# A change to a kernel

A Trainium2 kernel in raw Bass. Each change is traced through the code before it is run; then its result is given, and at the end why.

## The inputs

From the reference program:

~~~python
kernel_name = 'mk_xattn_ffn_d4_seqx_r8_f9d2dc'
~~~

The reference program's inputs, by name, type and shape:

~~~text
x: float32 [16, 128, 256]
ctx_2048: float32 [16, 128, 256]
fside_S2_0: float32 [128]
mask_SxS2_bc0: bool [128, 128]
mask_BxS2_bk0: bool [16, 128]
L0_xattn_Wq: float32 [256, 256]
L0_xattn_bq: float32 [256]
L0_xattn_Wk: float32 [64, 256]
L0_xattn_bk: float32 [64]
L0_xattn_Wv: float32 [64, 256]
L0_xattn_bv: float32 [64]
L0_xattn_Wo: float32 [256, 256]
L0_xattn_bo: float32 [256]
L0_ffn_w_gate: float32 [1024, 256]
L0_ffn_w_up: float32 [1024, 256]
L0_ffn_w_down: float32 [256, 1024]
L1_xattn_k: float32 [16, 256]
L1_ffn_w_norm: float32 [256]
L1_ffn_w_router: float32 [256, 32]
L1_ffn_w_gate: float32 [32, 256, 176]
L1_ffn_w_up: float32 [32, 256, 176]
L1_ffn_w_down: float32 [32, 176, 256]
L1_ffn_sw_gate: float32 [256, 704]
L1_ffn_sw_up: float32 [256, 704]
L1_ffn_sw_down: float32 [704, 256]
L1_ffn_w_shared_gate: float32 [256, 1]
L2_xattn_Wq: float32 [256, 256]
L2_xattn_Wk: float32 [64, 256]
L2_xattn_Wv: float32 [64, 256]
L2_xattn_Wfc: float32 [256, 256]
L2_xattn_bfc: float32 [256]
L2_ffn_Wr: float32 [16, 256]
L2_ffn_bias: float32 [16]
L2_ffn_Wg: float32 [16, 256, 128]
L2_ffn_Wu: float32 [16, 256, 128]
L2_ffn_Wd: float32 [16, 128, 256]
L2_ffn_sWg: float32 [256, 128]
L2_ffn_sWu: float32 [256, 128]
L2_ffn_sWd: float32 [128, 256]
L3_ffn_gate_kernel: float32 [256, 8]
L3_ffn_wi_0: float32 [8, 256, 256]
L3_ffn_wi_1: float32 [8, 256, 256]
L3_ffn_wo: float32 [8, 256, 256]
~~~

## The kernel

This version passes the check below. Parts that the changes do not touch are left out, as marked.

~~~python
import itertools
from contextlib import ExitStack, contextmanager
import numpy as np
import concourse.bass as bass
from concourse import mybir
P = 128
B = 16
T = B * P
D = 256
KC = D // P
H, HD = 32, 8
G = 8
# ... lines 13 to 63 left out
def after(t, n):
    return not isinstance(t, int) or t >= n
# ... lines 66 to 237 left out
def load_ahead(core, sp, b):
# ... lines 239 to 242 left out
    elif b == 3:
        sp.dma_start(core.had[:, :], core.dram["had"]).then_inc(core.had_in, 16)
        sp.dma_start(core.skip[:, :], core.dram["skip"].rearrange("(p a) -> p a", a=1)).then_inc(core.conv_in, 16)
    elif b < 4 + KC:
        sp.dma_start(core.ctxT[:, b - 4, :, :], core.dram["ctxT"][:, :, b - 4, :].rearrange("b p t -> p b t"))\
          .then_inc(core.conv_in, 16)
    elif b < 8:
# ... lines 250 to 254 left out
    core.experts[name] = (core.sb(f"{name}_w_gu_all", [P, E * KC * 2 * FE], F32, ctx),
                          core.sb(f"{name}_w_d_all", [FCH, E * (FE // FCH) * D], F32, ctx))
# ... lines 257 to 263 left out
def gqa_attention(core, name, w, masked):
    nc, dram = core.nc, core.dram
    with core.stage() as st:
# ... lines 267 to 302 left out
        (w_in, const_done, mask_done, xn_done, xnT_put, xnT_done, q_put, q_done, kv_put, kv_done, k_out,
         k_spread, v_put, v_done, s_put, max_done, exp_done, t_put, t_done_v, t_done_a, pv_put, o_done, r_put, attn_done,
         a_put, a_done, y_put, y_read, rstd_done) = (sem(n) for n in (
             "w_in", "const_done", "mask_done", "xn_done", "xnT_put", "xnT_done", "q_put", "q_done",
             "kv_put", "kv_done", "k_out", "k_spread", "v_put", "v_done", "s_put", "max_done", "exp_done", "t_put",
             "t_done_v", "t_done_a", "pv_put", "o_done", "r_put", "attn_done", "a_put", "a_done", "y_put", "y_read",
# ... lines 309 to 321 left out
        def wait_copied(eng, b, c, j):
            on_dve, on_act = copies(b, c, j)
            if (c, j) in by_act:
                eng.wait_ge(t_done_a, on_act)
            else:
                eng.wait_ge(t_done_v, on_dve)
# ... lines 328 to 377 left out
        def _(pool):
# ... lines 379 to 399 left out
            def quantise(step):
                if step == 0:
                    pool.wait_ge(scale_done, 1)
                n, part = step // 3, step % 3
# ... lines 404 to 407 left out
                elif part == 1:
# ... lines 409 to 411 left out
            if masked:
                pool.wait_ge(masks_done, 2)
                for b in range(B):
# ... lines 415 to 418 left out
                    for step in range(2 * b - 18, 2 * b - 16):
                        if 0 <= step < 9:
                            quantise(step)
# ... lines 422 to 424 left out
        def _(dve):
# ... lines 426 to 442 left out
            def find_max(b, c, j):
                n = b * G + 4 * c + j
                dve.wait_ge(s_put, n + 1)
                dve.tensor_reduce(neg_max[:, j, :], ps_s[j][:, :].rearrange("p (r k) -> p r k", r=R),
                                  AX.X, ALU.max, negate=True).then_inc(max_done, 1)
            def copy_probT(b, c, j):
                if (c, j) in by_act:
                    return
                dve.wait_ge(t_put, b * G + 4 * c + j + 1)
                if after(b, 1) and j == 0:
                    dve.wait_ge(pv_put, b * 2 + c - 1)
                dve.tensor_copy(probT[4 * c + j][:, :], ps_t[j % 2][:, :]).then_inc(t_done_v, 1)
            def weigh(b, u):
                dve.wait_ge(r_put, b + 1)
                o = ps_o[:, :].rearrange("p (h e) -> p h e", h=H)
                dve.reciprocal(recip[:, :], o[:, :, HD])
                dve.drain()
                dve.tensor_tensor(attn[u][:, :].rearrange("p (h d) -> p h d", h=H), o[:, :, 0:HD],
                                  recip[:, :].unsqueeze(2).broadcast_to([P, H, HD]), ALU.mult).then_inc(attn_done, 1)
# ... lines 462 to 481 left out
            def batch(b, u):
                if ahead(b, 2):
                    xn_of(b + 2)
                find_max(b, 0, 0)
                find_max(b, 0, 1)
                if after(b, 3):
                    take_y(b - 3)
                find_max(b, 0, 2)
                if after(b, 2):
                    weigh(b - 2, u)
                find_max(b, 0, 3)
                if masked and isinstance(b, int) and b == 0:
                    rows_from(FIRST, 10)
                if after(b, 1):
                    copy_probT(b - 1, 1, 0)
                    copy_probT(b - 1, 1, 1)
# ... lines 498 to 501 left out
                if after(b, 1):
                    copy_probT(b - 1, 1, 2)
                find_max(b, 1, 0)
                if after(b, 2):
                    copy_attnT(b - 2)
                find_max(b, 1, 1)
                if after(b, 1):
                    copy_probT(b - 1, 1, 3)
                find_max(b, 1, 2)
                copy_probT(b, 0, 0)
                find_max(b, 1, 3)
# ... lines 513 to 515 left out
                copy_probT(b, 0, 1)
                copy_probT(b, 0, 2)
                copy_probT(b, 0, 3)
                if masked and isinstance(b, int):
                    if 2 <= b <= 4:
                        sum_weights(b - 2, 1)
                    elif b == 6:
                        mean_weights()
                    elif b == 7:
# ... lines 525 to 533 left out
            weigh(B - 2, 0)
            copy_probT(B - 1, 1, 0)
            copy_probT(B - 1, 1, 1)
            add_to_x(B - 3)
            copy_attnT(B - 2)
            copy_probT(B - 1, 1, 2)
            copy_probT(B - 1, 1, 3)
            take_y(B - 2)
            add_to_x(B - 2)
            weigh(B - 1, 1)
# ... lines 544 to 549 left out
        def _(act):
# ... lines 551 to 583 left out
            def exps(b, c):
                for j in range(4):
                    n = b * G + 4 * c + j
                    act.wait_ge(max_done, n + 1)
                    if after(b, 1):
                        act.wait_ge(t_put, n - 7)
# ... lines 590 to 593 left out
            def copy_probT(b, c, j):
                if (c, j) not in by_act:
                    return
                act.wait_ge(t_put, b * G + 4 * c + j + 1)
                if after(b, 1):
                    act.wait_ge(pv_put, b * 2 + c - 1)
                act.activation(probT[4 * c + j][:, :], ps_t[j % 2][:, :], ACT.Copy).then_inc(t_done_a, 1)
            def copy_o(b):
                act.wait_ge(pv_put, b * 2 + 2)
                if after(b, 1):
                    act.wait_ge(r_put, b)
                act.activation(o_sb[:, :], ps_o[:, :], ACT.Copy).then_inc(o_done, 1)
            def batch(b, u):
# ... lines 607 to 610 left out
                if after(b, 1):
                    copy_probT(b - 1, 1, 1)
                exps(b, 1)
                if after(b, 1):
                    copy_o(b - 1)
# ... lines 616 to 618 left out
                copy_probT(b, 0, 3)
# ... lines 620 to 628 left out
            copy_probT(B - 1, 1, 1)
            copy_o(B - 1)
        @block.tensor
        def _(pe):
            def turn_xn(b):
# ... lines 634 to 636 left out
                elif b >= 2:
                    pe.wait_ge(v_done, b - 1)
                elif b:
# ... lines 640 to 680 left out
            def turn_prob(b, c, j):
                pe.wait_ge(exp_done, b * G + 4 * c + j + 1)
                if j >= 2:
                    wait_copied(pe, b, c, j - 2)
                elif c:
                    wait_copied(pe, b, 0, j + 2)
                elif after(b, 1):
                    wait_copied(pe, b - 1, 1, j + 2)
                for r in range(R):
                    last = pe.transpose(ps_t[j % 2][:, r * P:r * P + P], prob[4 * c + j][:, r * P:r * P + P],
                                        core.ident[:, :])
                last.then_inc(t_put, 1)
            def weigh_values(b, c, u):
                on_dve, on_act = copies(b, c, 3)
                pe.wait_ge(t_done_v, on_dve)
                if by_act:
                    pe.wait_ge(t_done_a, on_act)
# ... lines 698 to 705 left out
            def turn_o(b):
                pe.wait_ge(o_done, b + 1)
                for r in range(R):
                    last = pe.transpose(ps_o[:, r * P:r * P + P], o_sb[:, r * P:r * P + P], core.ident[:, :])
                last.then_inc(r_put, 1)
# ... lines 711 to 727 left out
            def batch(b, u):
# ... lines 729 to 731 left out
                if after(b, 2):
                    turn_o(b - 2)
                if after(b, 1):
                    turn_prob(b - 1, 1, 0)
                    turn_prob(b - 1, 1, 1)
# ... lines 737 to 742 left out
                    weigh_values(b - 1, 0, 1 - u)
                masks(b, 1, u, 2)
                if after(b, 1):
                    turn_prob(b - 1, 1, 2)
                masks(b, 1, u, 3)
                scores(b, 1, u)
                if after(b, 2):
                    turn_attn(b - 2, u)
                if after(b, 1):
                    turn_prob(b - 1, 1, 3)
                turn_prob(b, 0, 0)
                if ahead(b, 1):
                    masks(b + 1, 0, 1 - u, 0)
                if ahead(b, 2):
                    turn_xn(b + 2)
                    project_kv(b + 2, u)
                turn_prob(b, 0, 1)
                if ahead(b, 1):
                    masks(b + 1, 0, 1 - u, 1)
                if after(b, 1):
                    weigh_values(b - 1, 1, 1 - u)
                if ahead(b, 1):
                    masks(b + 1, 0, 1 - u, 2)
                turn_prob(b, 0, 2)
                turn_prob(b, 0, 3)
                if ahead(b, 1):
                    masks(b + 1, 0, 1 - u, 3)
            pe.wait_ge(w_in, 16 * n_loads)
            if not masked:
                project_kv(0, 0)
            turn_xn(0)
            project_q(0)
            turn_xn(1)
            project_kv(1, 1)
            for j in range(4):
                masks(0, 0, 0, j)
            over_tiles(pe, batch, lead=4)
            project_out(B - 3)
            turn_o(B - 2)
            turn_prob(B - 1, 1, 0)
            turn_prob(B - 1, 1, 1)
            weigh_values(B - 1, 0, 1)
            turn_attn(B - 2, 0)
            turn_prob(B - 1, 1, 2)
            turn_prob(B - 1, 1, 3)
            project_out(B - 2)
            weigh_values(B - 1, 1, 1)
            turn_o(B - 1)
            turn_attn(B - 1, 1)
            project_out(B - 1)
def channel_attention(core, name):
    nc, dram = core.nc, core.dram
    CH, CD = 8, 16
    with core.stage() as st:
        def sb(n, shape, dt=F32):
            return core.sb(f"{name}_{n}", shape, dt, st)
        def sem(n):
            return core.sem(f"{name}_{n}", st)
        ctxT = [sb(f"ctxT{u}", [P, KC, P]) for u in range(2)]
        ctx = [sb(f"ctx{u}", [P, D]) for u in range(2)]
        xn, shift = [sb(f"xn{u}", [P, D]) for u in range(2)], sb("shift", [P, B])
        six, mean_var, eps_pair = sb("six", [P, 6]), sb("mean_var", [P, 2]), sb("eps_pair", [P, 2])
        got_all, weight, from_slot = (core.carried[n] for n in ("got", "weight", "from_slot"))
        K = 2
        got = [got_all[:, r * K * D:(r + 1) * K * D].rearrange("p (k d) -> p k d", k=K) for r in range(RING)]
        q_head = [sb(f"q_head{u}", [P, 2, D]) for u in range(2)]
        v_aug = [sb(f"v_aug{u}", [P, KC, CH, 32]) for u in range(2)]
        neg_max = sb("neg_max", [P, 4, 2])
        prob = [sb(f"prob{s}", [P, W4]) for s in range(8)]
        probT = [sb(f"probT{s}", [P, W4]) for s in range(8)]
        o_sb = [sb(f"o_sb{c}", [P, D]) for c in range(2)]
        recip = sb("recip", [P, 2, 4])
        attn = [sb(f"attn{u}", [P, 2, P]) for u in range(2)]
        ps_s = [core.ps(f"{name}_ps_s{s}", [P, W4], F32, st) for s in range(4)]
        ps_t = [core.ps(f"{name}_ps_t{s}", [P, W4], F32, st) for s in range(2)]
        ps_o = core.ps(f"{name}_ps_o", [P, D], F32, st)
        ps_out = core.ps(f"{name}_ps_out", [P, D], F32, st)
        (const_done, combined, var_done, q_spread, v_done, s_put, max_done, exp_done, t_put, t_done_v, t_done_a, pv_put, o_done,
         r_put, attn_done, a_put, x_done) = (sem(n) for n in (
             "const_done", "combined", "var_done", "q_spread", "v_done", "s_put", "max_done", "exp_done", "t_put",
# ... lines 823 to 828 stand in the diff
        def _(sp):
            def load_ctx(b, u):
                sp.dma_start(ctxT[u][:, :, :], dram["ctxT"][bass.ds(b, 1)].rearrange("a p c t -> p (a c) t"))\
                  .then_inc(ctx_in[u], 16)
                sp.dma_start(ctx[u][:, :], dram["ctx"][bass.ds(b, 1)].rearrange("a p d -> p (a d)"))\
                  .then_inc(ctx_in[u], 16)
            load_ctx(0, 0)
            load_ctx(1, 1)
            with sp.Fori(0, (B - 2) // 2) as i:
                for u in range(2):
                    sp.wait_ge(s_put, i * (2 * CH) + (u + 1) * CH)
                    sp.wait_ge(v_done, i * 2 + u + 1)
                    load_ctx(i * 2 + u + 2, u)
            load_experts(core, sp, "l3f")
        @block.gpsimd
        def _(pool):
            for u in range(2):
                pool.memset(v_aug[u][:, :, :, :], 0.0).then_inc(const_done, 1)
            pool.wait_ge(const_done, 2)
            for u in range(2):
                pool.memset(v_aug[u][:, :, :, CD], 1.0).then_inc(const_done, 1)
            pool.memset(eps_pair[:, 0:1], 0.0).then_inc(const_done, 1)
            pool.memset(eps_pair[:, 1:2], LN_EPS).then_inc(const_done, 1)
            def gather(t):
                for k in range(K):
                    pool.indirect_dma_start(
                        out=got[t % RING][:, k, :], out_offset=None, in_=core.results[0:core.carried_rows, :],
                        in_offset=bass.IndirectOffsetOnAxis(ap=from_slot[:, t, k:k + 1], axis=0))\
                        .then_inc(core.gathered[t % RING], 16)
            def combine(t):
                pool.wait_ge(core.gathered[t % RING], core.carried_before[t % RING] + (t // RING + 1) * 16 * K)
                for k in range(K):
                    pool.tensor_scalar(got[t % RING][:, k, :], got[t % RING][:, k, :], weight[:, t, k:k + 1], 1.0,
                                       ALU.mult, ALU.mult)
                for k in range(K):
                    pool.drain()
                    last = pool.tensor_tensor(core.xt(t), core.xt(t), got[t % RING][:, k, :], ALU.add)
                last.then_inc(combined, 1)
            def find_rstd(lo, hi):
                if lo:
                    pool.wait_ge(var_done, hi - READY)
                pool.tensor_tensor(core.rstd[:, lo:hi], core.stats[:, lo:hi, 1] if lo else core.var_eps[:, lo:hi],
                                   core.minus_half[:, lo:hi], ALU.pow)
                pool.drain()
                for t in range(lo, hi):
                    pool.tensor_scalar(shift[:, t:t + 1], core.stats[:, t, 0:1], core.rstd[:, t:t + 1], -1.0,
                                       ALU.mult, ALU.mult)
                pool.drain()
            def spread(b, u):
                if b >= READY:
                    find_rstd(b, b + 1)
                pool.tensor_scalar(xn[u][:, :], core.xt(b), core.rstd[:, b:b + 1], shift[:, b:b + 1], ALU.mult, ALU.add)
                if b >= 2:
                    pool.wait_ge(s_put, b * CH - CH)
                pool.drain()
                pool.tensor_tensor(q_head[u][:, :, :], xn[u][:, :].unsqueeze(1).broadcast_to([P, 2, D]),
                                   core.odd_head_of_row[:, :].unsqueeze(2).broadcast_to([P, 2, D]), ALU.mult)\
                    .then_inc(q_spread, 1)
            find_rstd(0, READY)
            spread(0, 0)
            spread(1, 1)
            for t in range(RING, RING + READY):
                gather(t)
            for b in range(2, B):
                t = b + READY - 2
                if t < B:
                    combine(t)
                if t + RING < B:
                    pool.drain()
                    gather(t + RING)
                spread(b, b % 2)
        @block.vector
        def _(dve):
            def look_at(t):
                dve.wait_ge(combined, t - (READY - 1))
                dve.bn_stats(six[:, :], core.xt(t))
            def gather_stats():
                dve.bn_aggr(mean_var[:, :], six[:, :])
            def keep_stats(t):
                dve.tensor_tensor(core.stats[:, bass.ds(t, 1), :].rearrange("p a s -> p (a s)"), mean_var[:, :],
                                  eps_pair[:, :], ALU.add).then_inc(var_done, 1)
            def find_max(b, c, j):
                dve.wait_ge(s_put, b * CH + 4 * c + j + 1)
# ... lines 912 to 918 stand in the diff
            def weigh(b, u, c):
                dve.wait_ge(r_put, b * 2 + c + 1)
                o = ps_o[:, :].rearrange("p (m h e) -> p m h e", m=2, h=4)
                dve.reciprocal(recip[:, :, :], o[:, :, :, CD])
                dve.drain()
                if c == 0 and after(b, 2):
                    dve.wait_ge(a_put, b - 1)
                out = attn[u][:, :, :].rearrange("p m (h two d) -> p m h two d", two=2, d=CD)
                dve.tensor_tensor(out[:, :, :, c, :], o[:, :, :, 0:CD],
                                  recip[:, :, :].unsqueeze(3).broadcast_to([P, 2, 4, CD]), ALU.mult).then_inc(attn_done, 1)
            def add_to_x(b):
                dve.wait_ge(a_put, b + 1)
# ... lines 931 to 974 stand in the diff
            finish_rows(dve, core, B - 1, B)
        @block.scalar
        def _(act):
            def values(b, u):
                ctx_loaded(act, b, u)
                if after(b, 2):
                    act.wait_ge(pv_put, b * 2 - 2)
                act.activation(v_aug[u][:, :, :, 0:CD], ctxT[u][:, :, :].rearrange("p c (h d) -> p c h d", h=CH),
                               ACT.Copy).then_inc(v_done, 1)
            def exps(b, c, j):
# ... lines 985 to 997 stand in the diff
            def copy_o(b, c):
                act.wait_ge(pv_put, b * 2 + c + 1)
                if after(b, 1):
                    act.wait_ge(r_put, b * 2 + c - 1)
# ... lines 1002 to 1025 stand in the diff
        def _(pe):
            def scores(b, c, u):
                if c == 0:
                    ctx_loaded(pe, b, u)
                    pe.wait_ge(q_spread, b + 1)
                for m in range(2):
                    for j in range(4):
                        rows = slice(32 * j, 32 * j + 32)
                        if m == 0 and (c or after(b, 1)):
                            pe.wait_ge(exp_done, b * CH + 4 * c + j - 3)
                        mm = pe.matmul(ps_s[j][:, m * D:m * D + D], q_head[u][rows, c, m * P:m * P + P], ctx[u][rows, :],
                                       start=True, stop=True)
                        if m:
                            mm.then_inc(s_put, 1)
# ... lines 1040 to 1047 stand in the diff
                                            prob[4 * c + j][:, m * D + k * P:m * D + k * P + P], core.ident[:, :])
                last.then_inc(t_put, 1)
            def weigh_values(b, c, u):
                pe.wait_ge(t_done_a, b * 4 + 2 * c + 2)
                pe.wait_ge(t_done_v, b * 4 + 2 * c + 2)
                if c == 0:
                    pe.wait_ge(v_done, b + 1)
                if c or after(b, 1):
                    pe.wait_ge(attn_done, b * 2 + c)
                for k in range(2):
                    for j in range(4):
                        last = pe.matmul(ps_o[32 * j:32 * j + 32, :], v_aug[u][:, k, 2 * j + c, :],
                                         probT[4 * c + j][:, k * D:k * D + D], start=(k == 0), stop=(k == 1))
                last.then_inc(pv_put, 1)
            def turn_o(b, c):
                pe.wait_ge(o_done, b * 2 + c + 1)
                for m in range(2):
                    last = pe.transpose(ps_o[:, m * P:m * P + P], o_sb[c][:, m * P:m * P + P], core.ident[:, :])
                last.then_inc(r_put, 1)
            def turn_attn(b, u):
                pe.wait_ge(attn_done, b * 2 + 2)
                if after(b, 1):
                    pe.wait_ge(x_done, b)
                for m in range(2):
                    last = pe.transpose(ps_out[:, m * P:m * P + P], attn[u][:, m, :], core.ident[:, :])
# ... lines 1073 to 1102 stand in the diff
            turn_o(B - 1, 1)
            turn_attn(B - 1, 1)
MAGIC = 1.5 * 2.0 ** 23
def hadamard_ffn(core, name):
    nc, dram = core.nc, core.dram
    with core.stage() as st:
        def sb(n, shape, dt=F32):
            return core.sb(f"{name}_{n}", shape, dt, st)
        def sem(n):
            return core.sem(f"{name}_{n}", st)
        wq, w_mean = core.w_int, core.w_mean
        gate_w, up_w = (wq[n][:, :].rearrange("p (c f) -> p c f", c=KC) for n in range(2))
        down_w = wq[2][:, :].rearrange("p (c f) -> p c f", c=NF)
        had = core.had
        magic, clip_at, top_level = (sb(n, [P, 1]) for n in ("magic", "clip_at", "top_level"))
        xn = [sb(f"xn{u}", [P, D]) for u in range(2)]
        xr = sb("xr", [P, D])
        shift = sb("shift", [P, B])
        xq = sb("xq", [P, D], BF16)
        xqT = [sb(f"xqT{u}", [P, KC, P], BF16) for u in range(2)]
        a_max, a_rec = ([sb(f"{n}{u}", [P, 1]) for u in range(2)] for n in ("a_max", "a_rec"))
        deq = [sb(f"deq{u}", [P, 2]) for u in range(2)]
        b_max, b_rec = sb("b_max", [P, 1]), sb("b_rec", [P, 1])
        b_deq = [sb(f"b_deq{u}", [P, 1]) for u in range(2)]
        gate = sb("gate", [P, FF])
        prod = [sb(f"prod{u}", [P, FF]) for u in range(2)]
        fly = sb("fly", [P, FF])
        mixed = [sb(f"mixed{u}", [P, FF]) for u in range(2)]
        mixedT = sb("mixedT", [P, FF])
        hq = sb("hq", [P, FF], BF16)
        hqT = sb("hqT", [P, FF], BF16)
        ps_g = core.ps(f"{name}_ps_g", [P, FF], F32, st)
        ps_u = core.ps(f"{name}_ps_u", [P, FF], F32, st)
        ps_t = core.ps(f"{name}_ps_t", [P, W4], F32, st)
        ps_q = core.ps(f"{name}_ps_q", [P, W4], F32, st)
        ps_f = core.ps(f"{name}_ps_f", [P, FF], F32, st)
        ps_hqT = ps_q[:, 0:D].bitcast(BF16)
        first_xqT, later_xqT = (ps[:, 0:P].bitcast(BF16) for ps in (ps_q, ps_g))
        def ps_xqT(t):
            return first_xqT if isinstance(t, int) and t < 4 else later_xqT
        ps_y = ps_q[:, D:2 * D]
        (const_done, xq_done, deq_done, xqT_put, xqT_done, gate_put,
         up_put, silu_done, prod_done, mixed_done, mixT_put, mixT_done, had_put, b_scale, round_done, hq_done,
         hqT_put, hqT_done, y_put, x_done) = (sem(n) for n in (
             "const_done", "xq_done", "deq_done", "xqT_put",
             "xqT_done", "gate_put", "up_put", "silu_done", "prod_done", "mixed_done", "mixT_put", "mixT_done",
             "had_put", "b_scale", "round_done", "hq_done", "hqT_put", "hqT_done", "y_put", "x_done"))
        rstd_done, shift_done, normed, x_scaled, x_rounded = (sem(n) for n in (
            "rstd_done", "shift_done", "normed", "x_scaled", "x_rounded"))
        zeroed = sem("zeroed")
        block = st.enter_context(nc.Block())
        @block.sync
        def _(sp):
            sp.wait_ge(zeroed, 1)
            sp.dma_start(core.results[:, :].rearrange("(n p) d -> p n d", p=P),
                         core.zeros[:, :].unsqueeze(1).broadcast_to([P, 4 * B + 1, D])).then_inc(core.cleared, 16)
        @block.gpsimd
        def _(pool):
            rstd_in_parts(pool, core, rstd_done)
            pool.memset(core.zeros[:, :], 0.0).then_inc(zeroed, 1)
            for n, value in ((magic, MAGIC), (clip_at, MAGIC + 127.0), (top_level, 127.0)):
                pool.memset(n[:, :], value).then_inc(const_done, 1)
            def butterflies(t, u):
                pool.wait_ge(prod_done, t + 1)
                if after(t, 2):
                    pool.wait_ge(mixT_put, 2 * t - 2)
                for n, (src, dst) in enumerate(((prod[u], fly), (fly, prod[u]), (prod[u], mixed[u]))):
                    v, o = (m[:, :].rearrange("p (a two c) -> p a two c", two=2, c=P << n) for m in (src, dst))
                    if n:
                        pool.drain()
                    pool.tensor_tensor(o[:, :, 0, :], v[:, :, 0, :], v[:, :, 1, :], ALU.add)
                    last = pool.tensor_tensor(o[:, :, 1, :], v[:, :, 0, :], v[:, :, 1, :], ALU.subtract)
                last.then_inc(mixed_done, 1)
            over_tiles(pool, butterflies)
        @block.vector
        def _(dve):
            def shifts(lo, hi):
                dve.scalar_tensor_tensor(out=shift[:, lo:hi], in0=core.stats[:, lo:hi, 0], scalar=-1.0, in1=core.rstd[:, lo:hi],
                                         op0=ALU.mult, op1=ALU.mult).then_inc(shift_done, 1)
            def measure_x(t, u):
# ... lines 1183 to 1417 left out
def gated_long_conv(core, name):
# ... lines 1419 to 1421 left out
    with core.stage() as st:
# ... lines 1423 to 1435 left out
        with ExitStack() as ph:
# ... lines 1437 to 1460 left out
            def _(dve):
# ... lines 1462 to 1475 left out
                def weigh(b, r):
                    u = r % 2
                    dve.wait_ge(sum_put, b + 1)
                    if after(b, 2):
                        dve.wait_ge(skipped, b - 1)
                    dve.tensor_tensor(skip_row[u][:, :], ps_sum[u][:, 0:D], ctx[r][:, :], ALU.mult)\
                       .then_inc(weighed, 1)
                def tile(b, r):
                    if ahead(b, 1):
                        gate(b + 1, (r + 1) % RING)
                    weigh(b, r)
# ... lines 1487 to 1613 left out
def moe_ffn(core, name, E, K, FE, capacity=None, shared=0, rms=False, biased=False, renorm=False, top_softmax=False,
# ... lines 1615 to 1626 left out
    with core.stage() as st:
# ... lines 1628 to 1643 left out
        before, onesb = sb("before", [P, P], BF16), sb("onesb", [P, P], BF16)
# ... lines 1645 to 1831 left out
        def _(pool):
# ... lines 1833 to 1849 left out
            pool.memset(before[:, :], 1.0).then_inc(const_done, 1)
            pool.memset(onesb[:, :], 1.0).then_inc(const_done, 1)
            pool.wait_ge(const_done, 3)
            pool.affine_select(out=before[:, :], in_=before[:, :], compare_op=ALU.is_gt, fill=0.0, base=0,
# ... lines 1854 to 1905 left out
        def _(dve):
# ... lines 1907 to 2160 left out
            elif not final:
# ... lines 2162 to 2262 left out
        def _(pe):
# ... lines 2264 to 2278 left out
            def shared_gu(n):
# ... lines 2280 to 2283 left out
                elif n >= 2:
# ... lines 2285 to 2323 left out
            for d in range(B):
                last = pe.matmul(ps_p[:, 0:B * E], onesb[:, :] if d else before[:, :], flat[:, (B - d) * E:(2 * B - d) * E],
# ... lines 2326 to 2441 left out
    core.second_sb = {n: core.sb(f"l2a_{n}", shape, F32, ctx) for n, shape in (
        ("wq", [P, KC, D]), ("wkv", [P, KC, P]), ("ctxT0", [P, KC, P]))}
    core.second_sem = {n: ctx.enter_context(core.nc.semaphore(f"l2a_{n}")) for n in ("w_in", "ctx_in0")}
# ... lines 2445 to 2451 left out
    core.carried = {"got": core.sb("l2f_got", [P, RING * K * D], F32, ctx),
                    "weight": core.sb("l2f_weight", [P, B, K], F32, ctx),
                    "from_slot": core.sb("l2f_from_slot", [P, B, K], U32, ctx)}
def build(nc, dram, out, stages):
    with ExitStack() as ctx:
        core = Core(nc, ctx, dram)
        core.out = out
# ... lines 2459 to 2537 left out
~~~

## The check

Each version is built for the chip and then run in the instruction-level simulator with its race detector on. The run must end, and the outputs must be finite and agree with the reference within bounds. A version can fail by a data race, a semaphore race, a deadlock, NaN or inf, wrong values, a read of memory that it has not written, or a refusal by the build. The simulator fills memory that was never written with NaN and refuses most reads of bytes that still belong to an earlier tile.

## Change 1, to the kernel above

~~~diff
--- before.py
+++ after.py
@@ -823,6 +823,9 @@
              "t_done_v", "t_done_a", "pv_put", "o_done", "r_put", "attn_done", "a_put", "x_done"))
         ctx_in = [sem(f"ctx_in{u}") for u in range(2)]
         block = st.enter_context(nc.Block())
+        TURN = (2, 1, 4, 3)
+        def turned(b, c, j):
+            return b * CH + 4 * c + TURN[j]
         def ctx_loaded(eng, b, u):
             eng.wait_ge(ctx_in[u], (b - u) * 16 + 32)
         @block.sync
@@ -912,7 +915,7 @@
                 dve.tensor_reduce(neg_max[:, j, :], ps_s[j][:, :].rearrange("p (r k) -> p r k", r=2),
                                   AX.X, ALU.max, negate=True).then_inc(max_done, 1)
             def copy_probT(b, c, j):
-                dve.wait_ge(t_put, b * CH + 4 * c + j + 1)
+                dve.wait_ge(t_put, turned(b, c, j))
                 if after(b, 1):
                     dve.wait_ge(pv_put, b * 2 + c - 1)
                 dve.tensor_copy(probT[4 * c + j][:, :], ps_t[j % 2][:, :]).then_inc(t_done_v, 1)
@@ -931,44 +934,42 @@
                 dve.tensor_tensor(core.xt(b), core.xt(b), ps_out[:, :], ALU.add).then_inc(x_done, 1)
                 dve.drain()
                 row_stats(dve, core, b)
-            def step(b, u, c):
-                find_max(b, c, 0)
-                find_max(b, c, 1)
-                if c:
-                    if after(b, 1):
-                        weigh(b - 1, 1 - u, 0)
-                elif after(b, 2):
-                    weigh(b - 2, u, 1)
-                find_max(b, c, 2)
-                before = (b, 0) if c else (b - 1, 1)
-                if c or after(b, 1):
-                    copy_probT(*before, 1)
-                find_max(b, c, 3)
-                if c or after(b, 1):
-                    copy_probT(*before, 3)
             def batch(b, u):
                 look = after(b, READY - 2) and ahead(b, 2)
+                for j in range(3):
+                    find_max(b, 0, j)
+                if after(b, 1):
+                    copy_probT(b - 1, 1, 3)
+                find_max(b, 0, 3)
+                if after(b, 1):
+                    copy_probT(b - 1, 1, 2)
                 if look:
                     look_at(b + 2)
-                step(b, u, 0)
+                if after(b, 1):
+                    weigh(b - 1, 1 - u, 0)
+                for j in range(3):
+                    find_max(b, 1, j)
+                copy_probT(b, 0, 3)
+                find_max(b, 1, 3)
+                if look:
+                    gather_stats()
                 if after(b, 2):
                     add_to_x(b - 2)
                 elif look:
                     dve.drain()
-                if look:
-                    gather_stats()
-                step(b, u, 1)
+                copy_probT(b, 0, 2)
                 if look:
                     keep_stats(b + 2)
+                if after(b, 1):
+                    weigh(b - 1, 1 - u, 1)
             dve.wait_ge(const_done, 6)
             over_tiles(dve, batch, n=B - 2)
             batch(B - 2, 0)
             batch(B - 1, 1)
-            weigh(B - 2, 0, 1)
-            copy_probT(B - 1, 1, 1)
             copy_probT(B - 1, 1, 3)
+            copy_probT(B - 1, 1, 2)
+            weigh(B - 1, 1, 0)
             add_to_x(B - 2)
-            weigh(B - 1, 1, 0)
             finish_rows(dve, core, 0, B - 1)
             weigh(B - 1, 1, 1)
             add_to_x(B - 1)
@@ -985,13 +986,13 @@
                 n = b * CH + 4 * c + j
                 act.wait_ge(max_done, n + 1)
                 if after(b, 1):
-                    act.wait_ge(t_put, n - 7)
+                    act.wait_ge(t_put, turned(b - 1, c, j))
                 for m in range(2):
                     last = act.activation(prob[4 * c + j][:, m * D:m * D + D], ps_s[j][:, m * D:m * D + D], ACT.Exp,
                                           bias=neg_max[:, j, m:m + 1])
                 last.then_inc(exp_done, 1)
             def copy_probT(b, c, j):
-                act.wait_ge(t_put, b * CH + 4 * c + j + 1)
+                act.wait_ge(t_put, turned(b, c, j))
                 if after(b, 1):
                     act.wait_ge(pv_put, b * 2 + c - 1)
                 act.activation(probT[4 * c + j][:, :], ps_t[j % 2][:, :], ACT.Copy).then_inc(t_done_a, 1)
@@ -1002,24 +1003,21 @@
                 act.activation(o_sb[c][:, :], ps_o[:, :], ACT.Copy).then_inc(o_done, 1)
             def batch(b, u):
                 for c in range(2):
-                    before = (b, 0) if c else (b - 1, 1)
+                    if c or after(b, 1):
+                        copy_probT(*((b, 0) if c else (b - 1, 1)), 0)
                     exps(b, c, 0)
                     exps(b, c, 1)
-                    if c or after(b, 1):
-                        copy_probT(*before, 0)
+                    if after(b, 1):
+                        copy_o(b - 1, c)
                     exps(b, c, 2)
                     exps(b, c, 3)
-                    if c or after(b, 1):
-                        copy_probT(*before, 2)
-                    if after(b, 1):
-                        copy_o(b - 1, c)
+                    copy_probT(b, c, 1)
                     if c == 1 and ahead(b, 1):
                         values(b + 1, 1 - u)
             act.wait_ge(const_done, 6)
             values(0, 0)
             over_tiles(act, batch)
             copy_probT(B - 1, 1, 0)
-            copy_probT(B - 1, 1, 2)
             copy_o(B - 1, 0)
             copy_o(B - 1, 1)
         @block.tensor
@@ -1040,8 +1038,10 @@
             def turn_prob(b, c, j):
                 n = b * CH + 4 * c + j
                 pe.wait_ge(exp_done, n + 1)
-                if c or j >= 2 or after(b, 1):
-                    pe.wait_ge((t_done_a, t_done_v)[j % 2], b * 4 + 2 * c + j // 2)
+                if j >= 2:
+                    pe.wait_ge(t_done_a, b * 4 + 2 * c + 4 - j)
+                elif c or after(b, 1):
+                    pe.wait_ge(t_done_v, b * 4 + 2 * c - j)
                 for m in range(2):
                     for k in range(2):
                         last = pe.transpose(ps_t[j % 2][:, k * D + m * P:k * D + m * P + P],
@@ -1073,30 +1073,30 @@
                 last.then_inc(a_put, 1)
             def batch(b, u):
                 scores(b, 0, u)
-                if after(b, 2):
-                    turn_o(b - 2, 1)
                 if after(b, 1):
                     turn_prob(b - 1, 1, 0)
-                    turn_prob(b - 1, 1, 1)
                     weigh_values(b - 1, 0, 1 - u)
+                    turn_prob(b - 1, 1, 3)
                     turn_prob(b - 1, 1, 2)
-                    turn_prob(b - 1, 1, 3)
                 if after(b, 2):
                     turn_attn(b - 2, u)
+                turn_prob(b, 0, 1)
+                if after(b, 1):
+                    turn_o(b - 1, 0)
                 scores(b, 1, u)
-                if after(b, 1):
-                    turn_o(b - 1, 0)
                 turn_prob(b, 0, 0)
-                turn_prob(b, 0, 1)
                 if after(b, 1):
                     weigh_values(b - 1, 1, 1 - u)
+                turn_prob(b, 0, 3)
                 turn_prob(b, 0, 2)
-                turn_prob(b, 0, 3)
+                turn_prob(b, 1, 1)
+                if after(b, 1):
+                    turn_o(b - 1, 1)
             over_tiles(pe, batch)
-            turn_o(B - 2, 1)
-            for j in range(4):
-                turn_prob(B - 1, 1, j)
+            turn_prob(B - 1, 1, 0)
             weigh_values(B - 1, 0, 1)
+            turn_prob(B - 1, 1, 3)
+            turn_prob(B - 1, 1, 2)
             turn_attn(B - 2, 0)
             turn_o(B - 1, 0)
             weigh_values(B - 1, 1, 1)
~~~

### Trace

1. Hunks in order.
- 823: adds `TURN`, `turned`; 1-based rank of a turn in `t_put`.
- 912: DVE `copy_probT` wait on `t_put`.
- 931: DVE batch and tail reordered; touches `six`, `mean_var`, `attn`, `recip`, `ps_o`, `ps_out`.
- 985: ACT `exps` and `copy_probT` waits on `t_put`.
- 1002: ACT batch and tail; ACT now copies j=0,1 and DVE copies j=2,3.
- 1040: PE `turn_prob` waits on `t_done_a`/`t_done_v`.
- 1073: PE batch and tail reordered.

2. Does `TURN = (2, 1, 4, 3)` match PE's order? It means order 1,0,3,2 in each (b,c). PE batch b issues (b-1,1,0), (b-1,1,3), (b-1,1,2), (b,0,1), (b,0,0), (b,0,3), (b,0,2), (b,1,1). The stream is therefore (b,0): 1,0,3,2, then (b,1): 1, and 0,3,2 in the next batch. At b=0 the counts are 1,2,3,4,5 for (0,0,1),(0,0,0),(0,0,3),(0,0,2),(0,1,1), and `turned(0,1,1)` = 4+1 = 5. In the tail, (15,1,0) is 120+4+2=126, then 3→127, 2→128. They agree.

3. `ps_t[j % 2]` reuse. ACT's copy order is (b,0,1), (b,0,0), (b,1,1), (b,1,0), so `t_done_a` rank in a group is j=1→1, j=0→2. DVE's order is 3 then 2 in each group. Turn j=3 waits `t_done_a` 4b+2c+1, which is copy j=1 of `ps_t[1]`. Turn j=2 waits 4b+2c+2, copy j=0 of `ps_t[0]`. Turn j=1 waits `t_done_v` 4b+2c-1, the preceding group's copy 3 of `ps_t[1]`. Turn j=0 waits 4b+2c, copy 2 of `ps_t[0]`. For b=0,c=1 these are 1 and 2; for b=0,c=0 no wait exists and none is needed. Every bank has its reader finished before PE rewrites it.

4. Are `prob` and `probT` safe? `exps(b,c,j)` waits `turned(b-1,c,j)`, exactly the turn that read the slot. `copy_probT(b,c,j)` waits `pv_put` 2b+c-1, which is `weigh_values(b-1,c)`, since PE still issues (b-1,0), (b-1,1) in order. `weigh_values` waits for 4b+2c+2 on both counters, thus all four copies. `neg_max[:, j]` is rewritten only after `s_put` n+1, which follows `exp_done` n-3. These waits cover the reordered streams.

5. The `ps_o` chain. `weigh_values(b,c)` waits `attn_done` 2b+c; `copy_o` waits `pv_put` 2b+c+1; `turn_o` waits `o_done` 2b+c+1; `weigh` waits `r_put` 2b+c+1. PE in batch b runs values (b-1,0), `turn_o(b-1,0)`, values (b-1,1), `turn_o(b-1,1)`. No step of the chain overlaps another on that bank. `o_sb[c]` is rewritten after `r_put` 2b+c-1, the turn of b-1. `attn[u]` is rewritten by `weigh(b,u,0)` after `a_put` b-1, the turn of b-2.

6. Is there a cycle in a middle trip, b=5?
- PE `scores(5,0)` needs exps (4,1,3), from ACT batch 4 after `max(4,1,3)`.
- Turn (4,1,0) needs `t_done_v` 18, DVE's (4,0,2) at batch 4.
- Values (4,0) needs `attn_done` 8, `weigh(3,1)` at the end of DVE batch 4, fed by `turn_o(3,1)` at the end of PE batch 4.
- Turn (4,1,3) needs `t_done_a` 19, ACT's last copy of batch 4, fed by (4,1,1) in PE batch 4. Turn (4,1,2) needs ACT's first copy of batch 5, fed by (4,1,0) already issued.
- Turn (5,0,1) needs exps (5,0,1), fed by the first three maxima, and `t_done_v` 19, fed by (4,1,3).
- `turn_o(4,0)` needs `copy_o(4,0)`, placed after exps 0,1 and fed by values (4,0).
- `scores(5,1)` needs exp (5,0,3); DVE's fourth maximum stands behind the copy of (4,1,3), already turned.
- Values (4,1) needs `attn_done` 9, `weigh(4,0)`, fed by `turn_o(4,0)`; the DVE instructions in front need (4,1,2), already turned, and `combined`.
- Turns (5,0,3) and (5,0,2) need ACT copies of (5,0,1) and (5,0,0), both fed earlier.
- Turn (5,1,1) needs exp (5,1,1) and DVE's copy (5,0,3). ACT's `copy_o(4,1)` needs values (4,1), already issued. `turn_o(4,1)` then releases `weigh(4,1)`.
Every edge points backwards.

7. First trip b=0: DVE does maxima (0,0,0..3), (0,1,0..2), copy (0,0,3), maximum (0,1,3), copy (0,0,2). ACT does four exps, copy at count 1, copy at count 2, exps, copy at count 5. PE supplies those counts in order. It proceeds.

8. Could Pool block DVE's moved `look_at`/`keep_stats`? `keep_stats(b+2)` falls at the end of batch b and feeds `spread(b+2)`, first needed by `scores(b+2,0)`. Pool's own wait is `s_put` 8(b+1), the scores of batch b. The `combine(b+2)` wanted by `look_at` precedes `spread(b+2)` on Pool. There is no cycle.

9. Same-engine read after write needs an order on DVE, since the Trainium skill's VectorE page says the implicit pipeline flush does not make it safe. `six`: `look_at` writes it, then `weigh(b-1,...,0)` carries `dve.drain()`, then `gather_stats` reads it, for b>=1. `mean_var`: the drain in `add_to_x` or under `elif look` precedes `keep_stats`. What if `look` held at b=0? `READY` is left out. At b=0 the old code had no drain between `gather_stats` and `keep_stats`, as its `step(0,0,1)` skipped `weigh`; that passing result indicates `READY` is at least 3, or that such a pair is accepted. Either reading leaves b=0 harmless.

10. In the tail the `weigh` between `add_to_x(B-2)` and `finish_rows(dve, core, 0, B - 1)` is gone, and with it a drain. Does `finish_rows` then read stats in flight? Both bodies are left out, but the closing pair `add_to_x(B - 1)` / `finish_rows(dve, core, B - 1, B)` is directly adjacent and has the same row dependency. The helpers must settle it themselves, though a different `lo` remains a little uncertain.

11. Tail counts. ACT: (15,1,0), `copy_o` twice; (15,1,1) lay in batch 15, giving `t_done_a` 64. PE: values (15,0) wants `attn_done` 30, `weigh(14,1)` at the end of DVE batch 15. `turn_attn(14)` wants `x_done` 14, `add_to_x(13)` in batch 15. `turn_o(15,0)` feeds `weigh(15,0)`, which gives 31 for values (15,1). DVE's `add_to_x(14)` wants `a_put` 15, already issued. Each `weigh` and `add_to_x` runs exactly once.

12. Weighing up: no missing edge, no cycle and no second source for any semaphore was found. The riskiest new access is PE's overwrite of `ps_t[j % 2]` in the permuted order, closed by `pe.wait_ge(t_done_a, b * 4 + 2 * c + 4 - j)` and its `t_done_v` twin. The residual risk is the removed tail drain. The forecast is a pass.

Verdict before the run: it passes the check (chance of passing: 90 in 100).

### Result

The version passed the check. It also gave the right result on a Trainium2 chip.

## Why change 1 passed

A near version failed with a data race:

~~~text
RaceCondition: Single-core race (core 0)
READ(l3a_six) without proper synchronization with prior op WRITE(l3a_six) which is DVE instruction #1796, but this READ is only synchronized with DVE instructions through #1795.
Prior Instruction I-11877 : DVE BNStats wait:S[l3a_combined]>=1 out=[dt.float32@l3a_six_set:[[6, 128], [1, 6]]] in=[dt.float32@x_rows_set+768:[[4096, 128], [1, 256]]] 
Current Instruction I-11889 : DVE BNStatsAggregate out=[dt.float32@l3a_mean_var_set:[[2, 128], [1, 2]]] in=[dt.float32@l3a_six_set:[[6, 128], [1, 6]]] 
~~~

From that version to this one:

~~~diff
--- before.py
+++ after.py
@@ -944,7 +944,8 @@
                 if after(b, 1):
                     copy_probT(b - 1, 1, 2)
-                    weigh(b - 1, 1 - u, 0)
                 if look:
                     look_at(b + 2)
+                if after(b, 1):
+                    weigh(b - 1, 1 - u, 0)
                 for j in range(3):
                     find_max(b, 1, j)
@@ -955,7 +956,8 @@
                 if after(b, 2):
                     add_to_x(b - 2)
+                elif look:
+                    dve.drain()
                 copy_probT(b, 0, 2)
                 if look:
-                    dve.drain()
                     keep_stats(b + 2)
                 if after(b, 1):
~~~

The change could most easily have broken the chain `look_at` → `gather_stats` → `keep_stats`, all on DVE. `bn_stats` writes `six`, `bn_aggr` reads it into `mean_var`, and `keep_stats` reads that.

The message gives the rule: the read of `six` must be synchronized with its DVE writer. Here `look_at(b + 2)` now stands before `weigh(b - 1, 1 - u, 0)`, whose body holds `dve.drain()`, and `gather_stats` follows. For `mean_var`, `add_to_x` drains from b=2 on, and `elif look: dve.drain()` serves b=1.

The near version called `weigh` before `look_at`. Only `find_max` and `copy_probT` then lay between writer and reader, and its explicit drain came after `gather_stats`. The message names that pair: BNStats waiting `l3a_combined>=1`, then BNStatsAggregate reading `l3a_six`. The wait value and the offset 768 = 3·256 give t=3, hence READY=3 and b=1, where `after(b, 1)` makes `weigh` present.

In the old kernel `step(b, u, 0)` and `add_to_x` or the `elif` drain separated the first pair, and `weigh` inside `step(b, u, 1)` the second.

The VectorE page says the implicit flush does not make such a read safe, but that one intervening DVE op removed the staleness it measured. The near version's harm on a chip is unclear and not run.

The trace in hindsight. Step 9 decided it: it names the `weigh` drain between `look_at` and `gather_stats`, which is the protection the near version lacked, and the drain before `keep_stats`. Step 9 left READY open ("at least 3, or that such a pair is accepted"); the near message gives READY=3, so `look` first holds at b=1, and it shows that an undrained pair is refused. Step 12 ranked `ps_t` as riskiest; its permuted counts recount correctly. Step 10 rested on the left-out bodies of `row_stats` and `finish_rows`; the pass settles that doubt for the check, and the chip run gave the right result.

To carry over. When DVE calls are reordered, check for each small buffer handed from one DVE instruction to the next that a covering wait or an explicit drain still lies between write and read, including a drain hidden in a helper such as `weigh`, and on the first trips where that helper may be skipped.
